# A change to a kernel

A Trainium2 kernel in raw Bass. Each change is traced through the code before it is run; then its result is given, and at the end why.

## The inputs

From the reference program:

~~~python
kernel_name = 'mk_rec_standalone_d1_rec_r8_07e430'
~~~

The reference program's inputs, by name, type and shape:

~~~text
r_dense_x: float32 [2048, 13]
r_sparse_idx: int32 [2048, 26, 4]
L0_rec_emb_tables: float32 [26, 12500, 64]
L0_rec_bot_W0: float32 [512, 13]
L0_rec_bot_b0: float32 [512]
L0_rec_bot_W1: float32 [256, 512]
L0_rec_bot_b1: float32 [256]
L0_rec_bot_W2: float32 [64, 256]
L0_rec_bot_b2: float32 [64]
L0_rec_top_W0: float32 [512, 415]
L0_rec_top_b0: float32 [512]
L0_rec_top_W1: float32 [256, 512]
L0_rec_top_b1: float32 [256]
L0_rec_top_W2: float32 [1, 256]
L0_rec_top_b2: float32 [1]
~~~

## The kernel

This version passes the check below. Lines that stand in the diff are not repeated here, as marked.

~~~python
from contextlib import ExitStack
# ... lines 2 to 52 stand in the diff
        def ps(name, shape):
# ... lines 54 to 533 stand in the diff
    import numpy as np
    import concourse.bacc as bacc
# ... lines 536 to 554 stand in the diff
        "bb0": np.asarray(L0_rec_bot_b0),
# ... lines 556 to 565 stand in the diff
        "tb2": np.asarray(L0_rec_top_b2),
    }
    arrays = {f"in_{name}": np.ascontiguousarray(a) for name, a in arrays.items()}
    nc = bacc.Bacc("TRN2", target_bir_lowering=False, num_devices=1)
    args = [nc.dram_tensor(name, a.shape, mybir.dt.from_np(a.dtype), kind="ExternalInput").ap() for name, a in arrays.items()]
    out = nc.dram_tensor("out_y", (samples, 1), F32, kind="ExternalOutput").ap()
    dlrm_kernel(nc, *args, out)
    return run_bass_kernel_spmd(nc, [arrays], core_ids=[0]).results[0]["out_y"]
~~~

## The check

Each version is built for the chip and then run in the instruction-level simulator with its race detector on. The run must end, and the outputs must be finite and agree with the reference within bounds. A version can fail by a data race, a semaphore race, a deadlock, NaN or inf, wrong values, a read of memory that it has not written, or a refusal by the build. The simulator fills memory that was never written with NaN and refuses most reads of bytes that still belong to an earlier tile. The race detector takes semaphore waits and drains, with what follows from them, as order. Queue order serves between TensorE's matmuls and transposes, except in the row-tile case below; on another engine it does not order a compute instruction's write after an earlier compute instruction's read, whatever the distance. It also counts as data races, when nothing orders them, two engines on one PSUM bank and 32-partition quadrant, reads included; two matmuls from different row tiles of one tiling mode into one bank and quadrant; and two Pool instructions in which different Q7 cores both read or both write the same 16 partitions, the cores being counted from each operand's start partition. A wait on an engine's compute instruction covers its earlier compute instructions. Most reads of SBUF or PSUM bytes last written under another tensor's name are refused, padding included.

## Change 1, to the kernel above

~~~diff
--- before.py
+++ after.py
@@ -2,51 +2,48 @@
 import concourse.bass as bass
 from concourse import mybir
 F32 = mybir.dt.float32
-BF16 = mybir.dt.bfloat16
 I32 = mybir.dt.int32
 ALU = mybir.AluOpType
 ACT = mybir.ActivationFunctionType
 AX = mybir.AxisListType
 P = 128
-Q = 32
-ACT_SAMPLES, DVE_SAMPLES = (0, 1), (2, 3)
-def dlrm_kernel(nc, dense, sparse_idx, emb, bw0, bb0, bw1, bb1, bw2, bb2, tw0x, tw0z, tb0, tw1, tb1, tw2, tb2, out):
-    dense_in, groups, lanes = dense.shape
-    samples, tables, lookups = sparse_idx.shape
+LANES = 128
+FEATURES = 512
+X_AT = 448
+ONE_AT = 447
+def feature_start(pair):
+    if pair == 12:
+        return 0
+    if pair == 11:
+        return 52
+    return 128 + sum(4 * (k + 1) for k in range(pair + 1, 11))
+def dlrm_kernel(nc, dense, sparse_idx, emb, bw0, bb0, bw1, bb1, bw2, bb2, tw0, tw1, tb1, tw2, tb2, out):
+    dense_in, samples = dense.shape
+    _, tables, lookups = sparse_idx.shape
     rows_per_table = emb.shape[1]
     dim = emb.shape[2]
-    assert lanes == P and groups * lanes == samples
     vectors = tables + 1
-    assert 2 * dim == P and vectors <= Q
+    pairs = tables // 2
+    assert pairs == 13 and tables == 2 * pairs and 2 * dim == P
+    assert X_AT + dim == FEATURES and feature_start(0) + 4 <= ONE_AT
     h1, h2 = bw0.shape[1], bw1.shape[2]
-    t1, t2 = tw0x.shape[1], tw1.shape[2]
+    t1, t2 = tw0.shape[2], tw1.shape[2]
     kb1, kb2, kt1, kt2 = h1 // P, h2 // P, t1 // P, t2 // P
     assert kb1 == kt1 == 4 and kb2 == kt2 == 2
-    column_sets = -(-vectors // 4)
-    all_sets = range(column_sets)
-    first_sets, last_sets = range(0, 4), range(4, column_sets)
-    fetched_tables = tables - 1
-    kept = tables - 1
-    pairs = -(-fetched_tables // 2)
-    assert fetched_tables == 2 * pairs - 1 and pairs == 13
-    quads = [range(0, 4), range(4, 8), range(8, 12), range(12, 13)]
-    ids_a, ids_b = 7, pairs - 7
-    turns = 8
-    fours = lanes // turns // 4
-    chunk_rows = 125
-    chunks = rows_per_table // chunk_rows
-    assert chunk_rows * chunks == rows_per_table
-    batch = 5
-    batches = chunks // batch
-    ring = 5
-    early = ring
-    assert batches == 4 * ring
-    pieces = 4
-    piece = chunks // pieces
+    chunks = FEATURES // P
+    groups = -(-samples // LANES)
+    count = [min(LANES, samples - g * LANES) for g in range(groups)]
+    full = samples // LANES
+    spans = [range(b, min(b + 4, groups - 1)) for b in range(0, groups - 1, 4)] + [range(groups - 1, groups)]
+    span_of = {g: b for b, span in enumerate(spans) for g in span}
+    def columns(span):
+        return slice(span[0] * LANES, span[0] * LANES + sum(count[g] for g in span))
+    def width(span):
+        return sum(count[g] for g in span)
+    widest = max(width(span) for span in spans)
+    per_sample = tables * lookups
     emb_rows = emb.rearrange("t r d -> (t r) d")
-    kept_rows = emb[kept].rearrange("(p c) d -> p c d", c=chunks)
-    idx_by_lane = sparse_idx.rearrange("(p g) t l -> p (g t l)", g=groups)
-    per_group = tables * lookups
+    idx_flat = sparse_idx.rearrange("b t l -> b (t l)")
     with ExitStack() as ctx:
         def sb(name, shape, dt=F32):
             return ctx.enter_context(nc.sbuf_tensor(name, shape, dt))
@@ -54,480 +51,288 @@
             return ctx.enter_context(nc.psum_tensor(name, shape, F32))
         def sem(name):
             return ctx.enter_context(nc.semaphore(name))
-        raw_idx = sb("raw_idx", [P, groups * per_group], I32)
-        row_ids = sb("row_ids", [P, tables, lookups], I32)
+        raw_idx = sb("raw_idx", [P, groups, per_sample], I32)
+        row_ids = sb("row_ids", [P, groups, tables, lookups], I32)
         base_int = sb("base_int", [P, tables, lookups], I32)
-        table_base = sb("table_base", [P, tables, lookups])
-        fetched = sb("fetched", [P, pairs, 2, lookups, dim])
-        sums = sb("sums", [P, pairs, 2, dim])
+        table_base = sb("table_base", [P, per_sample])
+        fetched = sb("fetched", [P, 2, tables, lookups, dim])
+        vec = sb("vec", [P, 2, FEATURES + tables * dim])
+        products = sb("products", [P, 2, 2 * tables * dim])
         identity = sb("identity", [P, P])
-        ones = sb("ones", [P, P])
-        zeros = sb("zeros", [P, P], BF16)
-        vec = sb("vec", [dim + 1, lanes, Q])
-        z = sb("z", [P, column_sets, lanes])
-        raw_piece = sb("raw_piece", [chunk_rows, 2, piece, dim])
-        high_mid = sb("high_mid", [chunk_rows, chunks, 2 * dim], BF16)
-        low = sb("low", [chunk_rows, chunks, dim], BF16)
-        row_int = sb("row_int", [chunk_rows, chunks], I32)
-        row_of = sb("row_of", [chunk_rows, chunks])
-        onehot = sb("onehot", [chunk_rows, ring * batch, lookups * lanes], BF16)
-        spread = sb("spread", [P, lookups, lanes])
-        mid_sums = sb("mid_sums", [dim, lookups, lanes])
-        part_sums = sb("part_sums", [dim, 3, lanes])
-        high_mid_sum = sb("high_mid_sum", [dim, lanes])
-        dense_sb = sb("dense_sb", [dense_in + 1, groups * lanes])
+        ones = sb("ones", [1, P])
+        dense_sb = sb("dense_sb", [dense_in + 1, samples])
         bw0_sb = sb("bw0_sb", [dense_in + 1, h1])
         bw1_sb = sb("bw1_sb", [P, kb1, h2])
         bb1_sb = sb("bb1_sb", [P, kb2])
         bw2_sb = sb("bw2_sb", [P, kb2, dim])
-        bb2_sb = sb("bb2_sb", [dim, 1])
-        bh1 = sb("bh1", [P, kb1, lanes])
-        bh2 = sb("bh2", [P, kb2, lanes])
-        tw0x_sb = sb("tw0x_sb", [dim + 1, t1])
-        tw0z_sb = sb("tw0z_sb", [P, column_sets, t1])
+        bb2_sb = sb("bb2_sb", [1, dim])
+        bh1 = sb("bh1", [P, kb1, widest])
+        bh2 = sb("bh2", [P, kb2, samples])
+        tw0_sb = sb("tw0_sb", [P, chunks, t1])
         tw1_sb = sb("tw1_sb", [P, kt1, t2])
         tb1_sb = sb("tb1_sb", [P, kt2])
         tw2_sb = sb("tw2_sb", [P, kt2, 1])
         tb2_sb = sb("tb2_sb", [1, 1])
-        th1 = sb("th1", [P, kt1, lanes])
-        th2 = sb("th2", [P, kt2, lanes])
-        y = sb("y", [1, lanes, groups])
-        pair_ps = ps("pair_ps", [P, 4, lanes])
-        z_ps = [ps(f"z_ps{i}", [P, fours, P]) for i in range(2)]
-        index_ps = ps("index_ps", [P, lookups, lanes])
-        high_mid_ps = ps("high_mid_ps", [P, lookups, lanes])
-        low_ps = ps("low_ps", [P, lookups, lanes])
-        first_ps = ps("first_ps", [P, kt1, lanes])
-        rest_ps = ps("rest_ps", [P, 4, lanes])
+        turned = sb("turned", [P, 2, chunks, widest])
+        th1 = sb("th1", [P, kt1, widest])
+        th2 = sb("th2", [P, kt2, widest])
+        y = sb("y", [1, samples])
+        first_ps = ps("first_ps", [P, 4, 512])
+        second_ps = ps("second_ps", [P, 2, 512])
+        turn_ps = ps("turn_ps", [P, chunks, P])
+        x_ps = ps("x_ps", [P, 512])
         idx_first = sem("idx_first")
         idx_rest = sem("idx_rest")
         bot_loaded = sem("bot_loaded")
         top_loaded = sem("top_loaded")
         base_made = sem("base_made")
-        rows_made = sem("rows_made")
         identity_made = sem("identity_made")
         consts_set = sem("consts_set")
+        pads_set = sem("pads_set")
         ids_ready = sem("ids_ready")
-        gathered = [sem(f"gathered{k}") for k in range(pairs)]
-        reduced = sem("reduced")
-        quad_done = sem("quad_done")
-        quad_copied = sem("quad_copied")
+        gathered = [[sem(f"gathered{s}_{k}") for k in range(pairs)] for s in range(2)]
+        summed = sem("summed")
+        multiplied = sem("multiplied")
+        zreduced = sem("zreduced")
         bot1_done = sem("bot1_done")
         bot1_relu = sem("bot1_relu")
         bot2_done = sem("bot2_done")
         bot2_relu = sem("bot2_relu")
         bot3_done = sem("bot3_done")
         x_ready = sem("x_ready")
-        z_done = sem("z_done")
-        z_copied_act = sem("z_copied_act")
-        z_copied_dve = sem("z_copied_dve")
+        transposed = sem("transposed")
+        turned_made = sem("turned_made")
         top1_done = sem("top1_done")
         top1_relu = sem("top1_relu")
         top2_done = sem("top2_done")
         top2_relu = sem("top2_relu")
         top3_done = sem("top3_done")
         y_ready = sem("y_ready")
-        piece_in = [sem(f"piece_in{i}") for i in range(2)]
-        high_made = sem("high_made")
-        rest_made = sem("rest_made")
-        mid_made = sem("mid_made")
-        low_made = sem("low_made")
-        spread_made = sem("spread_made")
-        index_done = sem("index_done")
-        onehot_made = sem("onehot_made")
-        onehot_used = sem("onehot_used")
-        mid_copied = sem("mid_copied")
-        parts_summed = sem("parts_summed")
-        high_mid_added = sem("high_mid_added")
-        kept_ready = sem("kept_ready")
         stored = sem("stored")
         block = ctx.enter_context(nc.Block())
-        def z_from(turn, r, q, sets):
-            columns = slice(r * Q + 4 * sets[0] + q, r * Q + 4 * sets[-1] + 4, 4)
-            return z_ps[turn % 2][r * Q:(r + 1) * Q, :, columns].rearrange("p n j -> p j n")
-        def z_to(turn, r, q, sets):
-            return z[q * Q:(q + 1) * Q, sets[0]:sets[-1] + 1, turn * 4 * fours + r:(turn + 1) * 4 * fours:4]
         @block.sync
         def _(sp):
-            sp.dma_start(raw_idx[:, 0:per_group], idx_by_lane[:, 0:per_group]).then_inc(idx_first, 16)
-            sp.dma_start(raw_idx[:, per_group:], idx_by_lane[:, per_group:]).then_inc(idx_rest, 16)
-            for n in range(pieces):
-                if n == 2:
-                    sp.dma_start(tw0x_sb[0:dim, :], tw0x).then_inc(top_loaded, 16)
-                    sp.dma_start(tw0x_sb[dim:dim + 1, :], tb0.rearrange("(a n) -> a n", a=1)).then_inc(top_loaded, 16)
-                    sp.dma_start(tw0z_sb[:, :, :], tw0z).then_inc(top_loaded, 16)
-                    sp.dma_start(tw1_sb[:, :, :], tw1).then_inc(top_loaded, 16)
-                    sp.dma_start(tb1_sb[:, :], tb1).then_inc(top_loaded, 16)
-                    sp.dma_start(tw2_sb[:, :, :], tw2).then_inc(top_loaded, 16)
-                    sp.dma_start(tb2_sb[:, :], tb2.rearrange("(a n) -> a n", a=1)).then_inc(top_loaded, 16)
-                if n >= 2:
-                    sp.wait_ge(low_made, n - 1)
-                sp.dma_start(raw_piece[:, n % 2, :, :], kept_rows[:, n * piece:(n + 1) * piece, :]).then_inc(piece_in[n % 2], 16)
-            sp.wait_ge(y_ready, groups)
-            sp.dma_start(out.rearrange("(a n) c -> a (n c)", a=1), y.rearrange("a p g -> a (p g)")).then_inc(stored, 16)
-            sp.wait_ge(stored, 16)
+            sp.dma_start(raw_idx[0:count[0], 0, :], idx_flat[0:LANES, :]).then_inc(idx_first, 16)
+            sp.dma_start(raw_idx[0:LANES, 1:full, :],
+                         idx_flat[LANES:full * LANES, :].rearrange("(g p) n -> p g n", p=LANES)).then_inc(idx_rest, 16)
+            if full < groups:
+                sp.dma_start(raw_idx[0:count[full], full, :], idx_flat[full * LANES:, :]).then_inc(idx_rest, 16)
+            sp.dma_start(tw0_sb[:, :, :], tw0).then_inc(top_loaded, 16)
+            sp.dma_start(tw1_sb[:, :, :], tw1).then_inc(top_loaded, 16)
+            sp.dma_start(tb1_sb[:, :], tb1).then_inc(top_loaded, 16)
+            sp.dma_start(tw2_sb[:, :, :], tw2).then_inc(top_loaded, 16)
+            sp.dma_start(tb2_sb[:, :], tb2.rearrange("(a n) -> a n", a=1)).then_inc(top_loaded, 16)
+            for b, span in enumerate(spans):
+                sp.wait_ge(y_ready, b + 1)
+                sp.dma_start(out[columns(span), :].rearrange("n a -> a n"), y[0:1, columns(span)]).then_inc(stored, 16)
+            sp.wait_ge(stored, 16 * len(spans))
         @block.gpsimd
         def _(pool):
             pool.iota(base_int[:, :, :], pattern=[[rows_per_table, tables], [0, lookups]], base=0,
                       channel_multiplier=0).then_inc(base_made, 1)
             pool.wait_ge(base_made, 1)
-            pool.tensor_copy(table_base[:, :, :], base_int[:, :, :]).then_inc(base_made, 1)
-            pool.iota(row_int[:, :], pattern=[[1, chunks]], base=0, channel_multiplier=chunks).then_inc(rows_made, 1)
-            pool.wait_ge(rows_made, 1)
-            pool.tensor_copy(row_of[:, :], row_int[:, :]).then_inc(rows_made, 1)
+            pool.tensor_copy(table_base[:, :], base_int[:, :, :].rearrange("p t l -> p (t l)")).then_inc(base_made, 1)
             pool.memset(identity[:, :], 0.0).then_inc(identity_made, 1)
             pool.wait_ge(identity_made, 1)
             pool.affine_select(out=identity[:, :], in_=identity[:, :], compare_op=ALU.not_equal, fill=1.0, base=0,
                                pattern=[[-1, P]], channel_multiplier=1).then_inc(identity_made, 1)
-            pool.wait_ge(rows_made, 2)
-            pool.wait_ge(identity_made, 2)
-            def gather(pair_range, end=fetched_tables):
-                for k in pair_range:
-                    for t in range(2 * k, min(2 * k + 2, end)):
+            pool.wait_ge(ids_ready, 1)
+            for g in range(groups):
+                if g == 1:
+                    pool.wait_ge(ids_ready, 2 if full == groups else 3)
+                for k in range(pairs):
+                    if g >= 2:
+                        pool.wait_ge(summed, pairs * (g - 2) + k + 1)
+                    for t in range(2 * k, 2 * k + 2):
                         for l in range(lookups):
                             pool.indirect_dma_start(
-                                out=fetched[:, k, t % 2, l, :], out_offset=None, in_=emb_rows,
-                                in_offset=bass.IndirectOffsetOnAxis(ap=row_ids[:, t, l:l + 1], axis=0),
-                            ).then_inc(gathered[k], 16)
-            pool.wait_ge(ids_ready, 1)
-            gather(range(0, ids_a))
-            pool.wait_ge(ids_ready, 2)
-            gather(range(ids_a, pairs), tables)
-            due_a = pool.alloc_register("due_a")
-            due_b = pool.alloc_register("due_b")
-            pool.reg_mov(due_a, 3)
-            with pool.Fori(1, groups):
-                pool.wait_ge(ids_ready, due_a)
-                pool.reg_add(due_b, due_a, 1)
-                gather(range(0, ids_a))
-                pool.wait_ge(ids_ready, due_b)
-                pool.reg_add(due_a, due_b, 1)
-                gather(range(ids_a, pairs))
+                                out=fetched[0:count[g], g % 2, t, l, :], out_offset=None, in_=emb_rows,
+                                in_offset=bass.IndirectOffsetOnAxis(ap=row_ids[0:count[g], g, t, l:l + 1], axis=0),
+                            ).then_inc(gathered[g % 2][k], 16)
         @block.scalar
         def _(act):
             act.dma_start(bw0_sb[1:dense_in + 1, :], bw0).then_inc(bot_loaded, 16)
             act.dma_start(bw0_sb[0:1, :], bb0.rearrange("(a n) -> a n", a=1)).then_inc(bot_loaded, 16)
-            act.dma_start(dense_sb[1:dense_in + 1, :], dense.rearrange("k g p -> k (g p)")).then_inc(bot_loaded, 16)
+            act.dma_start(dense_sb[1:dense_in + 1, :], dense).then_inc(bot_loaded, 16)
             act.dma_start(bw1_sb[:, :, :], bw1).then_inc(bot_loaded, 16)
             act.dma_start(bb1_sb[:, :], bb1).then_inc(bot_loaded, 16)
             act.dma_start(bw2_sb[:, :, :], bw2).then_inc(bot_loaded, 16)
-            act.dma_start(bb2_sb[:, :], bb2).then_inc(bot_loaded, 16)
-            for n in range(pieces):
-                part = slice(n * piece, (n + 1) * piece)
-                act.wait_ge(piece_in[n % 2], 16 * (n // 2 + 1))
-                act.activation(high_mid[:, part, 0:dim], raw_piece[:, n % 2, :, :], ACT.Copy).then_inc(high_made, 1)
-                act.wait_ge(rest_made, n + 1)
-                act.activation(high_mid[:, part, dim:2 * dim], raw_piece[:, n % 2, :, :], ACT.Copy).then_inc(mid_made, 1)
-            def copy_mid(g):
-                act.wait_ge(onehot_used, batches * g)
-                act.activation(mid_sums[:, :, :], high_mid_ps[dim:P, :, :], ACT.Copy).then_inc(mid_copied, 1)
-            def copy_quads(g, gathers, first_quad, end_quad):
-                for n in range(first_quad, end_quad):
-                    quad = quads[n]
-                    first, count = 2 * quad[0] + 1, len(quad)
-                    act.wait_ge(quad_done, len(quads) * g + (n + 1))
-                    last = act.activation(vec[0:dim, :, first:first + 2 * count:2].rearrange("p b k -> p k b"),
-                                          pair_ps[0:dim, 0:count, :], ACT.Copy)
-                    if 2 * quad[-1] + 1 < gathers:
-                        last = act.activation(vec[0:dim, :, first + 1:first + 2 * count:2].rearrange("p b k -> p k b"),
-                                              pair_ps[dim:P, 0:count, :], ACT.Copy)
-                    last.then_inc(quad_copied, 1)
-            def copy_z(begun, sets):
-                for turn in range(turns):
-                    act.wait_ge(z_done, begun + (turn + 1))
-                    for r in ACT_SAMPLES:
-                        for q in range(4):
-                            last = act.activation(z_to(turn, r, q, sets), z_from(turn, r, q, sets), ACT.Copy)
-                    last.then_inc(z_copied_act, 1)
-            def finish(g):
-                act.wait_ge(top3_done, g + 1)
-                act.activation(y[0:1, :, bass.ds(g, 1)].rearrange("a b g -> a (b g)"), rest_ps[0:1, 3, :],
-                               ACT.Sigmoid, bias=tb2_sb[0:1, 0:1]).then_inc(y_ready, 1)
-            def group(g, gathers):
-                copy_quads(g, gathers, 0, len(quads))
-                copy_mid(g + 1)
-                copy_z(turns * g, all_sets)
-                finish(g)
-            def last_group(g):
-                copy_quads(g, fetched_tables, 0, 2)
-                copy_z(turns * g, first_sets)
-                copy_quads(g, fetched_tables, 2, len(quads))
-                copy_z(turns * (g + 1), last_sets)
-                finish(g)
-            act.wait_ge(top_loaded, 16 * 7)
-            group(0, tables)
-            with act.Fori(1, groups - 1) as g:
-                group(g, fetched_tables)
-            last_group(groups - 1)
+            act.dma_start(bb2_sb[:, :], bb2.rearrange("(a n) -> a n", a=1)).then_inc(bot_loaded, 16)
+            def bottom(b):
+                n = width(spans[b])
+                act.wait_ge(bot1_done, b + 1)
+                act.activation(bh1[:, :, 0:n], first_ps[:, :, 0:n], ACT.Relu).then_inc(bot1_relu, 1)
+                act.wait_ge(bot2_done, b + 1)
+                for m in range(kb2):
+                    last = act.activation(bh2[:, m, columns(spans[b])], second_ps[:, m, 0:n], ACT.Relu,
+                                          bias=bb1_sb[:, m:m + 1])
+                last.then_inc(bot2_relu, 1)
+            def place_x(g):
+                act.wait_ge(bot3_done, g + 1)
+                if g >= 2:
+                    act.wait_ge(zreduced, pairs * (g - 1))
+                    act.wait_ge(transposed, 2 * (g - 1))
+                act.activation(vec[0:count[g], g % 2, X_AT:X_AT + dim], x_ps[0:count[g], 0:dim],
+                               ACT.Relu).then_inc(x_ready, 1)
+            def place_features(g):
+                b = span_of[g]
+                at = slice((g - spans[b][0]) * LANES, (g - spans[b][0]) * LANES + count[g])
+                act.wait_ge(transposed, 2 * g + 1)
+                if b >= 2:
+                    act.wait_ge(top1_done, b - 1)
+                act.activation(turned[:, b % 2, 1:chunks, at], turn_ps[:, 1:chunks, 0:count[g]],
+                               ACT.Copy).then_inc(turned_made, 1)
+                act.wait_ge(transposed, 2 * g + 2)
+                act.activation(turned[:, b % 2, 0, at], turn_ps[:, 0, 0:count[g]], ACT.Copy).then_inc(turned_made, 1)
+            def top(b):
+                n = width(spans[b])
+                act.wait_ge(top1_done, b + 1)
+                act.activation(th1[:, :, 0:n], first_ps[:, :, 0:n], ACT.Relu).then_inc(top1_relu, 1)
+                act.wait_ge(top2_done, b + 1)
+                for m in range(kt2):
+                    last = act.activation(th2[:, m, 0:n], second_ps[:, m, 0:n], ACT.Relu, bias=tb1_sb[:, m:m + 1])
+                last.then_inc(top2_relu, 1)
+                act.wait_ge(top3_done, b + 1)
+                act.activation(y[0:1, columns(spans[b])], first_ps[0:1, 0, 0:n], ACT.Sigmoid,
+                               bias=tb2_sb[0:1, 0:1]).then_inc(y_ready, 1)
+            act.wait_ge(bot_loaded, 16 * 7)
+            bottom(0)
+            place_x(0)
+            place_x(1)
+            for b in range(1, len(spans)):
+                bottom(b)
+            act.wait_ge(top_loaded, 16 * 5)
+            for g in range(groups):
+                place_features(g)
+                if g + 2 < groups:
+                    place_x(g + 2)
+                if g == spans[span_of[g]][-1]:
+                    top(span_of[g])
         @block.vector
         def _(dve):
-            def make_ids(column, half, end=fetched_tables):
-                at = slice(0, 2 * ids_a) if half == 0 else slice(2 * ids_a, end)
-                index = raw_idx[:, bass.ds(column, per_group)].rearrange("p (t l) -> p t l", l=lookups)
-                dve.tensor_tensor(row_ids[:, at, :], index[:, at, :], table_base[:, at, :], ALU.add).then_inc(ids_ready, 1)
-            def spread_indices(column):
-                index = raw_idx[:, bass.ds(column, per_group)].rearrange("p (t l) -> p l t", l=lookups)[:, :, kept:kept + 1]
-                dve.tensor_tensor(spread[:, :, :], index.to_broadcast([P, lookups, lanes]),
-                                  identity[:, :].unsqueeze(1).to_broadcast([P, lookups, lanes]),
-                                  ALU.mult).then_inc(spread_made, 1)
-            def make_onehot(n):
-                for k in range(batch):
-                    c = n * batch + k
-                    last = dve.tensor_scalar(onehot[:, n % ring * batch + k, :],
-                                             index_ps[0:chunk_rows, :, :].rearrange("p l b -> p (l b)"),
-                                             row_of[:, c:c + 1], None, ALU.is_equal)
-                last.then_inc(onehot_made, 1)
-            def reduce(g, k, gathers, next_column):
-                tables_here = min(2, gathers - 2 * k)
-                if k < pairs - 1:
-                    dve.wait_ge(gathered[k], 16 * lookups * 2 * (g + 1))
-                else:
-                    dve.wait_ge(gathered[k], 16 * lookups * (g + 2))
-                dve.tensor_reduce(sums[:, k, 0:tables_here, :],
-                                  fetched[:, k, 0:tables_here, :, :].rearrange("p t l d -> p t d l"),
-                                  AX.X, ALU.add).then_inc(reduced, 1)
-                if next_column is not None and k == ids_a - 1:
-                    make_ids(next_column, 0)
-                if next_column is not None and k == pairs - 1:
-                    make_ids(next_column, 1)
-            def add_parts(g):
-                dve.wait_ge(mid_copied, g)
-                for n, rows in enumerate((high_mid_ps[0:dim, :, :], mid_sums[:, :, :], low_ps[0:dim, :, :])):
-                    last = dve.tensor_reduce(part_sums[:, n, :], rows.rearrange("p l b -> p b l"), AX.X, ALU.add)
-                last.then_inc(parts_summed, 1)
-                dve.wait_ge(parts_summed, g)
-                dve.tensor_tensor(high_mid_sum[:, :], part_sums[:, 0, :], part_sums[:, 1, :], ALU.add).then_inc(high_mid_added, 1)
-                dve.wait_ge(high_mid_added, g)
-                dve.tensor_tensor(vec[0:dim, :, 1 + kept], high_mid_sum[:, :], part_sums[:, 2, :], ALU.add).then_inc(kept_ready, 1)
-            def relu(g, n):
-                if n == "top1":
-                    dve.wait_ge(top1_done, g + 1)
-                    dve.tensor_scalar(th1[:, :, :], first_ps[:, :, :], 0.0, None, ALU.max).then_inc(top1_relu, 1)
-                if n == "top2":
-                    dve.wait_ge(top2_done, g + 1)
-                    for m in range(kt2):
-                        last = dve.tensor_scalar(th2[:, m, :], rest_ps[:, m, :], tb1_sb[:, m:m + 1], 0.0, ALU.add, ALU.max)
-                    last.then_inc(top2_relu, 1)
-                if n == "bot1":
-                    dve.wait_ge(bot1_done, g + 1)
-                    dve.tensor_scalar(bh1[:, :, :], first_ps[:, :, :], 0.0, None, ALU.max).then_inc(bot1_relu, 1)
-                if n == "bot2":
-                    dve.wait_ge(bot2_done, g + 1)
-                    for m in range(kb2):
-                        last = dve.tensor_scalar(bh2[:, m, :], rest_ps[:, m, :], bb1_sb[:, m:m + 1], 0.0, ALU.add, ALU.max)
-                    last.then_inc(bot2_relu, 1)
-                if n == "x":
-                    dve.wait_ge(bot3_done, g + 1)
-                    dve.tensor_scalar(vec[0:dim, :, 0], rest_ps[0:dim, 2, :], bb2_sb[:, 0:1], 0.0, ALU.add,
-                                      ALU.max).then_inc(x_ready, 1)
-            def copy_z(begun, sets):
-                for turn in range(turns):
-                    dve.wait_ge(z_done, begun + (turn + 1))
-                    for r in DVE_SAMPLES:
-                        for q in range(4):
-                            last = dve.tensor_copy(z_to(turn, r, q, sets), z_from(turn, r, q, sets))
-                    last.then_inc(z_copied_dve, 1)
-            def group(g, gathers, prepare):
-                next_column = (g + 1) * per_group
-                def ahead(first, end):
-                    for n in range(first, end) if prepare else ():
-                        dve.wait_ge(onehot_used, batches * g + (batches + n - ring + 1))
-                        make_onehot(n)
-                for k in range(4):
-                    reduce(g, k, gathers, next_column)
-                for k in range(4, 12):
-                    for n in range(early + 2 * (k - 4), min(early + 2 * (k - 4) + 2, batches)):
-                        dve.wait_ge(onehot_used, batches * g + (n - ring + 1))
-                        make_onehot(n)
-                    reduce(g, k, gathers, next_column)
-                if prepare:
-                    spread_indices((g + 2) * per_group)
-                reduce(g, pairs - 1, gathers, next_column)
-                copy_z(turns * g, all_sets)
-                add_parts(g + 1)
-                if prepare:
-                    dve.wait_ge(index_done, g + 2)
-                ahead(0, 2)
-                relu(g, "top1")
-                ahead(2, 3)
-                relu(g, "top2")
-                relu(g + 1, "bot1")
-                ahead(3, 4)
-                relu(g + 1, "bot2")
-                ahead(4, early)
-                relu(g + 1, "x")
-            def last_group(g):
-                for k in range(0, 8):
-                    reduce(g, k, fetched_tables, None)
-                copy_z(turns * g, first_sets)
-                for k in range(8, pairs):
-                    reduce(g, k, fetched_tables, None)
-                copy_z(turns * (g + 1), last_sets)
-                relu(g, "top1")
-                relu(g, "top2")
             dve.wait_ge(base_made, 2)
             dve.wait_ge(idx_first, 16)
-            make_ids(0, 0)
-            make_ids(0, 1, tables)
+            def make_ids(n, first, end):
+                dve.tensor_tensor(row_ids[0:n, first:end, :, :].rearrange("p g t l -> p g (t l)"),
+                                  raw_idx[0:n, first:end, :],
+                                  table_base[0:n, :].unsqueeze(1).to_broadcast([n, end - first, per_sample]),
+                                  ALU.add).then_inc(ids_ready, 1)
+            make_ids(count[0], 0, 1)
             dve.memset(ones[:, :], 1.0)
-            dve.memset(zeros[:, :], 0.0)
-            dve.memset(dense_sb[0:1, :], 1.0)
-            dve.memset(vec[0:dim, :, vectors:Q], 0.0)
-            dve.memset(vec[dim:dim + 1, :, 0], 1.0).then_inc(consts_set, 1)
-            dve.wait_ge(identity_made, 2)
-            dve.wait_ge(idx_rest, 16)
-            spread_indices(per_group)
-            dve.wait_ge(bot_loaded, 16 * 7)
-            relu(0, "bot1")
-            relu(0, "bot2")
-            relu(0, "x")
-            for n in range(pieces):
-                part = slice(n * piece, (n + 1) * piece)
-                raw = raw_piece[:, n % 2, :, :]
-                dve.wait_ge(high_made, n + 1)
-                dve.tensor_tensor(raw, raw, high_mid[:, part, 0:dim], ALU.subtract).then_inc(rest_made, 1)
-                dve.wait_ge(mid_made, n + 1)
-                dve.tensor_tensor(low[:, part, :], raw, high_mid[:, part, dim:2 * dim], ALU.subtract).then_inc(low_made, 1)
-            dve.wait_ge(rows_made, 2)
-            dve.wait_ge(index_done, 1)
-            for n in range(early):
-                make_onehot(n)
-            dve.wait_ge(top_loaded, 16 * 7)
-            group(0, tables, True)
-            with dve.Fori(1, groups - 2) as g:
-                group(g, fetched_tables, True)
-            group(groups - 2, fetched_tables, False)
-            last_group(groups - 1)
+            dve.memset(dense_sb[0:1, :], 1.0).then_inc(consts_set, 1)
+            dve.wait_ge(idx_rest, 16 if full == groups else 32)
+            make_ids(LANES, 1, full)
+            if full < groups:
+                make_ids(count[full], full, groups)
+            dve.memset(vec[:, :, feature_start(11) + 48:P], 0.0)
+            dve.memset(vec[:, :, feature_start(0) + 4:ONE_AT], 0.0)
+            dve.memset(vec[:, :, ONE_AT:ONE_AT + 1], 1.0).then_inc(pads_set, 1)
+            def vectors_of(g, first, end):
+                return vec[0:count[g], g % 2, X_AT + first * dim:X_AT + end * dim].rearrange("p (i d) -> p i d", d=dim)
+            def sum_lookups(g, k):
+                dve.wait_ge(gathered[g % 2][k], 16 * 2 * lookups * (g // 2 + 1))
+                dve.tensor_reduce(vectors_of(g, 2 * k + 1, 2 * k + 3),
+                                  fetched[0:count[g], g % 2, 2 * k:2 * k + 2, :, :].rearrange("p t l d -> p t d l"),
+                                  AX.X, ALU.add).then_inc(summed, 1)
+            def multiply(g, k):
+                n = 2 * k + 2
+                shape = [count[g], 2, n, dim]
+                if k == 0:
+                    dve.wait_ge(x_ready, g + 1)
+                dve.wait_ge(summed, pairs * g + k + 1)
+                dve.tensor_tensor(products[0:count[g], k % 2, 0:2 * n * dim].rearrange("p (t i d) -> p t i d", t=2, d=dim),
+                                  vectors_of(g, 0, n).unsqueeze(1).to_broadcast(shape),
+                                  vectors_of(g, n - 1, n + 1).unsqueeze(2).to_broadcast(shape),
+                                  ALU.mult).then_inc(multiplied, 1)
+            def reduce_products(g, k):
+                n = 2 * k + 2
+                if k == 0 and g >= 2:
+                    dve.wait_ge(transposed, 2 * (g - 1))
+                dve.wait_ge(multiplied, pairs * g + k + 1)
+                dve.tensor_reduce(vec[0:count[g], g % 2, feature_start(k):feature_start(k) + 2 * n],
+                                  products[0:count[g], k % 2, 0:2 * n * dim].rearrange("p (i d) -> p i d", d=dim),
+                                  AX.X, ALU.add).then_inc(zreduced, 1)
+            for g in range(groups):
+                for k in range(pairs):
+                    sum_lookups(g, k)
+                    multiply(g, k)
+                    reduce_products(g, k)
         @block.tensor
         def _(pe):
-            def bottom(g, follows):
+            def bottom(b):
+                n = width(spans[b])
+                if b > 0:
+                    pe.wait_ge(bot2_relu, b)
                 for m in range(kb1):
-                    last = pe.matmul(first_ps[:, m, :], bw0_sb[:, m * P:(m + 1) * P], dense_sb[:, bass.ds(g * lanes, lanes)],
+                    last = pe.matmul(first_ps[:, m, 0:n], bw0_sb[:, m * P:(m + 1) * P], dense_sb[:, columns(spans[b])],
                                      start=True, stop=True)
                 last.then_inc(bot1_done, 1)
-                pe.wait_ge(bot1_relu, g + 1)
-                if follows:
-                    pe.wait_ge(y_ready, g)
+                pe.wait_ge(bot1_relu, b + 1)
                 for m in range(kb2):
                     for k in range(kb1):
-                        last = pe.matmul(rest_ps[:, m, :], bw1_sb[:, k, m * P:(m + 1) * P], bh1[:, k, :],
+                        last = pe.matmul(second_ps[:, m, 0:n], bw1_sb[:, k, m * P:(m + 1) * P], bh1[:, k, 0:n],
                                          start=(k == 0), stop=(k == kb1 - 1))
                 last.then_inc(bot2_done, 1)
-                pe.wait_ge(bot2_relu, g + 1)
+            def make_x(g):
+                at = slice(g * LANES, g * LANES + count[g])
+                if g > 0:
+                    pe.wait_ge(x_ready, g)
                 for k in range(kb2):
-                    last = pe.matmul(rest_ps[0:dim, 2, :], bw2_sb[:, k, :], bh2[:, k, :],
-                                     start=(k == 0), stop=(k == kb2 - 1))
-                last.then_inc(bot3_done, 1)
-            def broadcast_indices(g):
-                pe.wait_ge(spread_made, g)
-                pe.matmul(index_ps[:, :, :].rearrange("p l b -> p (l b)"), ones[:, :],
-                          spread[:, :, :].rearrange("p l b -> p (l b)"), start=True, stop=True).then_inc(index_done, 1)
-            high_mid_out = high_mid_ps[:, :, :].rearrange("p l b -> p (l b)")
-            low_out = low_ps[0:dim, :, :].rearrange("p l b -> p (l b)")
-            both = ((high_mid, high_mid_out), (low, low_out))
-            def add_batch(first_chunk, slot, opens, closes):
-                for k in range(batch):
-                    for weights, rows in both:
-                        w = weights[:, bass.ds(first_chunk + k, 1), :].rearrange("p c d -> p (c d)")
-                        last = pe.matmul(rows, w, onehot[:, slot * batch + k, :],
-                                         start=(opens and k == 0), stop=(closes and k == batch - 1))
-                last.then_inc(onehot_used, 1)
-            def add_round(n, made, opens=False, closes=False):
-                for slot in range(ring):
-                    pe.wait_ge(onehot_made, made + (slot + 1))
-                    add_batch((n * ring + slot) * batch, slot, opens and slot == 0, closes and slot == ring - 1)
-            def transposes(g, n, gathers):
-                if n > 0:
-                    pe.wait_ge(quad_copied, len(quads) * g + n)
-                for k in quads[n]:
-                    pe.wait_ge(reduced, pairs * g + (k + 1))
-                    width = P if 2 * k + 1 < gathers else dim
-                    last = pe.matmul(pair_ps[0:width, k - quads[n][0], :],
-                                     sums[:, k, 0:width // dim, :].rearrange("p t d -> p (t d)"),
-                                     identity[:, :], start=True, stop=True)
-                last.then_inc(quad_done, 1)
-            def gram(begun, sets):
-                for turn in range(turns):
-                    if turn >= 2:
-                        pe.wait_ge(z_copied_act, begun + (turn - 1))
-                        pe.wait_ge(z_copied_dve, begun + (turn - 1))
-                    columns = slice(4 * sets[0], 4 * sets[-1] + 4)
-                    for n in range(fours):
-                        b = 4 * (turn * fours + n)
-                        four = vec[0:dim, b:b + 4, :]
-                        last = pe.matmul(z_ps[turn % 2][:, n, :].rearrange("p (b j) -> p b j", b=4)[:, :, columns],
-                                         four.rearrange("p b i -> p (b i)"), four[:, :, columns],
-                                         start=True, stop=True)
-                    last.then_inc(z_done, 1)
-            def top_first(begun, sets):
-                pe.wait_ge(z_copied_act, begun + turns)
-                pe.wait_ge(z_copied_dve, begun + turns)
-                for m in range(kt1):
-                    if sets[0] == 0:
-                        pe.matmul(first_ps[:, m, :], tw0x_sb[:, m * P:(m + 1) * P], vec[:, :, 0],
-                                  start=(m == 0), stop=False, skip_group_check=True)
-                    for c in sets:
-                        last = pe.matmul(first_ps[:, m, :], tw0z_sb[:, c, m * P:(m + 1) * P], z[:, c, :],
-                                         start=False, stop=(c == column_sets - 1), skip_group_check=True)
-                return last
-            def top_rest(g):
-                pe.wait_ge(top1_relu, g + 1)
+                    pe.matmul(x_ps[0:count[g], 0:dim], bh2[:, k, at], bw2_sb[:, k, :], start=(k == 0), stop=False)
+                pe.matmul(x_ps[0:count[g], 0:dim], ones[0:1, 0:count[g]], bb2_sb[0:1, :], start=False,
+                          stop=True).then_inc(bot3_done, 1)
+            def transposes(g):
+                if g > 0:
+                    pe.wait_ge(turned_made, 2 * g)
+                pe.wait_ge(zreduced, pairs * g + pairs - 2)
+                for c in range(1, chunks):
+                    last = pe.transpose(turn_ps[:, c, 0:count[g]], vec[0:count[g], g % 2, c * P:(c + 1) * P],
+                                        identity[0:count[g], 0:count[g]])
+                last.then_inc(transposed, 1)
+                pe.wait_ge(zreduced, pairs * g + pairs)
+                pe.transpose(turn_ps[:, 0, 0:count[g]], vec[0:count[g], g % 2, 0:P],
+                             identity[0:count[g], 0:count[g]]).then_inc(transposed, 1)
+            def top(b):
+                n = width(spans[b])
+                if b > 0:
+                    pe.wait_ge(y_ready, b)
+                pe.wait_ge(turned_made, 2 * spans[b][-1] + 1)
+                for c in (1, 2, 3, 0):
+                    if c == 0:
+                        pe.wait_ge(turned_made, 2 * spans[b][-1] + 2)
+                    for m in range(kt1):
+                        last = pe.matmul(first_ps[:, m, 0:n], tw0_sb[:, c, m * P:(m + 1) * P], turned[:, b % 2, c, 0:n],
+                                         start=(c == 1), stop=(c == 0))
+                last.then_inc(top1_done, 1)
+                pe.wait_ge(top1_relu, b + 1)
                 for m in range(kt2):
                     for k in range(kt1):
-                        last = pe.matmul(rest_ps[:, m, :], tw1_sb[:, k, m * P:(m + 1) * P], th1[:, k, :],
+                        last = pe.matmul(second_ps[:, m, 0:n], tw1_sb[:, k, m * P:(m + 1) * P], th1[:, k, 0:n],
                                          start=(k == 0), stop=(k == kt1 - 1))
                 last.then_inc(top2_done, 1)
-                pe.wait_ge(top2_relu, g + 1)
+                pe.wait_ge(top2_relu, b + 1)
                 for k in range(kt2):
-                    last = pe.matmul(rest_ps[0:1, 3, :], tw2_sb[:, k, :], th2[:, k, :],
+                    last = pe.matmul(first_ps[0:1, 0, 0:n], tw2_sb[:, k, :], th2[:, k, 0:n],
                                      start=(k == 0), stop=(k == kt2 - 1))
                 last.then_inc(top3_done, 1)
-            def group(g, gathers, prepare):
-                transposes(g, 0, gathers)
-                if gathers < tables:
-                    pe.wait_ge(kept_ready, g)
-                add_round(0, batches * g, opens=True)
-                add_round(1, batches * g + ring)
-                transposes(g, 1, gathers)
-                add_round(2, batches * g + 2 * ring)
-                add_round(3, batches * g + 3 * ring, closes=True)
-                transposes(g, 2, gathers)
-                transposes(g, 3, gathers)
-                if prepare:
-                    broadcast_indices(g + 2)
-                pe.wait_ge(x_ready, g + 1)
-                pe.wait_ge(quad_copied, len(quads) * g + len(quads))
-                gram(turns * g, all_sets)
-                top_first(turns * g, all_sets).then_inc(top1_done, 1)
-                top_rest(g)
-                bottom(g + 1, True)
-            def last_group(g):
-                transposes(g, 0, fetched_tables)
-                transposes(g, 1, fetched_tables)
-                pe.wait_ge(x_ready, g + 1)
-                pe.wait_ge(kept_ready, g)
-                pe.wait_ge(quad_copied, len(quads) * g + 2)
-                gram(turns * g, first_sets)
-                top_first(turns * g, first_sets)
-                transposes(g, 2, fetched_tables)
-                transposes(g, 3, fetched_tables)
-                pe.wait_ge(quad_copied, len(quads) * (g + 1))
-                gram(turns * (g + 1), last_sets)
-                top_first(turns * (g + 1), last_sets).then_inc(top1_done, 1)
-                top_rest(g)
             pe.wait_ge(bot_loaded, 16 * 7)
             pe.wait_ge(consts_set, 1)
-            bottom(0, False)
-            broadcast_indices(1)
-            pe.wait_ge(low_made, pieces)
-            pe.wait_ge(mid_made, pieces)
+            bottom(0)
+            pe.wait_ge(bot2_relu, 1)
+            make_x(0)
+            make_x(1)
+            for b in range(1, len(spans)):
+                bottom(b)
+            pe.wait_ge(bot2_relu, len(spans))
             pe.wait_ge(identity_made, 2)
-            pe.wait_ge(top_loaded, 16 * 7)
-            group(0, tables, True)
-            with pe.Fori(1, groups - 2) as g:
-                group(g, fetched_tables, True)
-            group(groups - 2, fetched_tables, False)
-            last_group(groups - 1)
+            pe.wait_ge(pads_set, 1)
+            pe.wait_ge(top_loaded, 16 * 5)
+            for g in range(groups):
+                transposes(g)
+                if g + 2 < groups:
+                    make_x(g + 2)
+                if g == spans[span_of[g]][-1]:
+                    top(span_of[g])
 def kernel(r_dense_x, r_sparse_idx, L0_rec_emb_tables, L0_rec_bot_W0, L0_rec_bot_b0, L0_rec_bot_W1, L0_rec_bot_b1,
            L0_rec_bot_W2, L0_rec_bot_b2, L0_rec_top_W0, L0_rec_top_b0, L0_rec_top_W1, L0_rec_top_b1, L0_rec_top_W2,
            L0_rec_top_b2):
@@ -536,19 +341,21 @@
     from concourse.bass_utils import run_bass_kernel_spmd
     samples, tables, _ = r_sparse_idx.shape
     dim = L0_rec_emb_tables.shape[2]
-    groups = samples // P
-    vectors = tables + 1
     def transposed(w):
         w = np.asarray(w)
         return w.T.reshape(w.shape[1] // P, P, w.shape[0]).transpose(1, 0, 2)
     def by_partition(b):
         return np.asarray(b).reshape(-1, P).T
     top_w0 = np.asarray(L0_rec_top_W0)
-    top_w0z = np.zeros((P, -(-vectors // 4), top_w0.shape[0]), top_w0.dtype)
-    j, i = np.tril_indices(vectors, k=-1)
-    top_w0z[Q * (j % 4) + i, j // 4, :] = top_w0[:, dim:].T
+    tw0 = np.zeros((FEATURES, top_w0.shape[0]), top_w0.dtype)
+    tw0[X_AT:X_AT + dim] = top_w0[:, :dim].T
+    tw0[ONE_AT] = np.asarray(L0_rec_top_b0)
+    for j in range(1, tables + 1):
+        k = (j - 1) // 2
+        at = feature_start(k) + ((j - 1) % 2) * (2 * k + 2)
+        tw0[at:at + j] = top_w0[:, dim + j * (j - 1) // 2:dim + j * (j + 1) // 2].T
     arrays = {
-        "dense": np.asarray(r_dense_x).reshape(P, groups, -1).transpose(2, 1, 0),
+        "dense": np.asarray(r_dense_x).T,
         "sparse_idx": np.asarray(r_sparse_idx),
         "emb": np.asarray(L0_rec_emb_tables),
         "bw0": np.asarray(L0_rec_bot_W0).T,
@@ -556,10 +363,8 @@
         "bw1": transposed(L0_rec_bot_W1),
         "bb1": by_partition(L0_rec_bot_b1),
         "bw2": transposed(L0_rec_bot_W2),
-        "bb2": np.asarray(L0_rec_bot_b2).reshape(-1, 1),
-        "tw0x": top_w0[:, :dim].T,
-        "tw0z": top_w0z,
-        "tb0": np.asarray(L0_rec_top_b0),
+        "bb2": np.asarray(L0_rec_bot_b2),
+        "tw0": tw0.reshape(FEATURES // P, P, -1).transpose(1, 0, 2),
         "tw1": transposed(L0_rec_top_W1),
         "tb1": by_partition(L0_rec_top_b1),
         "tw2": transposed(L0_rec_top_W2),
~~~

### Trace

1. The diff in order.
 - Constants: `FEATURES = 512`, `X_AT = 448`, `ONE_AT = 447`, `feature_start`. BF16 and the one-hot path go.
 - Shapes: `groups`, `count`, `full`, `spans`, `widest`.
 - SBUF: `vec` [P,2,2176], `products` [P,2,3328], two-slot `fetched`, `turned`, wider `bh1`/`th1`/`th2`.
 - PSUM: `first_ps` [P,4,512], `second_ps` [P,2,512], `turn_ps` [P,4,128], `x_ps` [P,512].
 - Semaphores: `pads_set`, 26 `gathered`, `summed`, `multiplied`, `zreduced`, `transposed`, `turned_made`.
 - sync, gpsimd, scalar, vector and tensor programs are rewritten as Python loops.
 - Host: `tw0` is packed by feature position and `dense` is transposed.

2. Space. PSUM per partition: 8192 + 4096 + 2048 + 2048 = 16384 bytes, exactly 8 banks. So `first_ps` is banks 0-3, `second_ps` 4-5, `turn_ps` bank 6, `x_ps` bank 7. All four `turn_ps` chunks (4 * 128 * 4 = 2048 bytes) lie in one bank. In SBUF `vec` takes 17408, `products` 26624, `turned` 16384, and `fetched` 13312 per lookup. The old `index_ps` held lookups * 128 columns of one matmul, so lookups is at most 4 and `fetched` at most 53248. The sample count is 2048, and the samples-sized buffers grow by a few bytes per sample; the total, about 197 KiB, stays under about 208 KiB.

3. Feature layout. Pair 12 covers 0..52, pair 11 covers 52..100, and the memset fills 100..128. Pair 10 starts at 128 with length 44, pair 9 at 172, and pair 0 at 128 + 4*(2+...+11) = 388, ending at 392. The memset fills 392..447, the one is at 447, and x occupies 448..512. Vectors 0..26 end at 448 + 27*64 = 2176. No column is unwritten before a transpose.

4. Weights. `multiply(g, k)` has n = 2k+2 and forms v_i * v_(n-1+t). For t=0, j = 2k+1 and i runs through j itself; `tw0[at:at+j]` leaves the square at zero weight. For t=1, j = 2k+2 and all n entries are used. The host offset `((j - 1) % 2) * (2 * k + 2)` agrees. Values are right.

5. Operand form of `multiply`: three free dims on each of three patterns, all starting at partition 0. The Trainium skill's scalar-operand page names the tensor_tensor layout as three 3-D patterns, and partitions are carried apart from them. Legal.

6. Does `products` suffer a write after a read? `multiply(g, 2)` reuses slot 0, read by `reduce_products(g, 0)`. Between them `multiply(g, 1)` waits `summed` at 13g+2, whose instruction is issued after that reduce and so covers it. At the group edge slot 0 is read by pair 12 and rewritten by pair 0 of the next group; `dve.wait_ge(summed, pairs * g + k + 1)` covers the reduce there too.

7. Gathers. For g >= 2 pool waits `summed` at 13(g-2)+k+1 before refilling slot g%2. Each `gathered[s][k]` then carries one group at a time, with total 32*lookups*(g//2+1). This matches the vector wait. `ids_ready` is 1, then 2 (3 with a partial group), as waited. `table_base` and the index loads are waited before `make_ids`.

8. `vec` vectors written by `sum_lookups(g, ..)` follow `multiply(g-2, ..)` reads; the vector engine waited on `multiplied` in every reduce of g-2. x of slot g%2 is rewritten after `zreduced` 13(g-1) and `transposed` 2(g-1). Features are rewritten after `transposed` 2(g-1). All ordered.

9. Bottom path. `bottom(1)` waits `bot2_relu` 1. `second_ps` is rewritten after that same wait. `bh1` is rewritten by scalar only after it passed `bot2_done` of the previous span. `make_x(g)` waits `x_ready` g, so `x_ps` is free, and `bh2` is covered by `bot2_relu`. `ones` and row 0 of `dense_sb` are covered by `consts_set`. No fault.

10. `transposes(0)` and `place_features(0)`. PE first waits `zreduced` 11, writes chunks 1..3 of `turn_ps`, and raises `transposed` to 1. It then waits only `pe.wait_ge(zreduced, pairs * g + pairs)`, that is 13, and writes `turn_ps[:, 0, 0:count[g]]`. Scalar waits `transposed` at `2 * g + 1` = 1 and reads `turn_ps[:, 1:chunks, 0:count[g]]`. Is the chunk-0 write ordered with that read? The bytes are disjoint, but both accesses use bank 6 on all four quadrants.

11. Search for an order. `zreduced` 13 comes from vector, whose waits in group 0 are on `gathered`, `x_ready` 1, `summed` and `multiplied`. None depends on `turned_made` 1. The scalar read waits only for `transposed` 1, not 2. `turned_made` is next waited by PE at the start of `transposes(1)`, or in `top`, after the chunk-0 write. Nothing orders the pair in either direction. The PSUM page of the Trainium skill says a TensorE write and a ScalarE read on one bank and quadrant collide even at disjoint columns. The check counts this as a data race.

12. Middle trip g=5: scalar reads after `transposed` 11, PE writes chunk 0 after `zreduced` 78; `turned_made` 10 covers only group 4. The same gap holds, and again at the last group. Slow vector work between `zreduced` 11 and 13 may separate them in time, but supplies no order.

13. Remaining places. In `top(b)`, `turned` is waited through `turned_made`, and the b%2 reuse through `top1_done` b-1. `th1`, `th2` and `first_ps` are guarded by `top2_done`, the relu semaphores and `y_ready`. PE and scalar run the groups in the same sequence, x being made two groups ahead, so no wait cycle appears. Every output store waits `y_ready`.

14. Weighing: the build appears clean, values and termination hold, and the one fault is the unordered chunk-0 transpose against the scalar copy of chunks 1..3 in the `turn_ps` bank. It exists in every group on every schedule for an order-based detector. The forecast is a data race by PSUM bank conflict.

Verdict before the run: it fails with a data race (chance of passing: 4 in 100).

### Result

The version failed with a data race.

~~~text
PsumBankConflict: PSUM bank conflict (core 0): PE WRITE(turn_ps) and the earlier Activation READ(turn_ps) both use PSUM bank 6, partitions 0-31, and nothing orders them: the earlier instruction is Activation instruction #25 and engine PE is only synchronized with Activation instructions through #24.
Prior Instruction I-5297 : ACT Activation wait:S[transposed]>=1 out=[dt.float32@turned_set+512:[[4096, 128], [512, 3], [1, 128]]] in=[dt.float32@turn_ps_set+128:[[512, 128], [1, 384]], 0, 1, 0] func=ActivationFunctionType.Copy  update:S[turned_made]++1
Current Instruction I-6839 :  PE Matmult wait:S[zreduced]>=13 out=[dt.float32@turn_ps_set:[[512, 128], [1, 128]]] in=[dt.float32@identity_set:[[128, 128], [1, 128]], dt.float32@vec_set:[[4352, 128], [1, 128]]] start_tensor_calc=True stop_tensor_calc=True is_transpose=True tile_size=(128, 128) tile_position=(0, 0)  update:S[transposed]++1
~~~

## Trying a fix

Steps 10 and 11 found this: I-6839, waiting only for zreduced 13, is the chunk-0 transpose; I-5297 is the chunks-1..3 copy, Activation #25, while PE has synchronized through #24. PE needs a wait for turned_made at 2g+1 before every chunk-0 transpose.

~~~diff
--- before.py
+++ after.py
@@ -291,4 +291,5 @@
                 last.then_inc(transposed, 1)
                 pe.wait_ge(zreduced, pairs * g + pairs)
+                pe.wait_ge(turned_made, 2 * g + 1)
                 pe.transpose(turn_ps[:, 0, 0:count[g]], vec[0:count[g], g % 2, 0:P],
                              identity[0:count[g], 0:count[g]]).then_inc(transposed, 1)
~~~

The count 2g+1 is raised by the copy of chunks 1..3, so the chunk-0 write follows that read in every group; the next increment needs transposed 2g+2 and comes later still. The copy needs only transposed 2g+1 and an earlier top1_done, so no cycle forms. No space is added. The other banks are guarded by relu, x_ready and y_ready waits; a hidden fault past this point is the remaining risk. Chance of passing: 91 in 100.

The patched version passed the check.

The run confirms that the one added wait gives the detector its order at every chunk-0 transpose. The patched version was not run on a chip. The patch cures the fault and gives up the overlap of that transpose with the copy of chunks 1 to 3. The forecast's "The copy needs only" leaves out the queue: where there is a group g+1, `place_x(g + 1)` comes first, with waits on `bot3_done` and, from g=1, on `zreduced` and `transposed`; after the last group of a span, that span's `top` comes first too. All these waits are met by work that does not need the chunk-0 transpose of group g. No other place needs mending.

## Why change 1 failed

The deciding rule, from the PSUM page and the stated check, is bank × quadrant, not bytes. Before the change, `pair_ps` also held four transposed blocks in 2048 bytes, but PE wrote a whole quad before raising `quad_done`, and `pe.wait_ge(quad_copied, len(quads) * g + n)` held the next quad back until the copies were done.

A chip can be harmed: by the PSUM page, an overlapping TensorE write and ScalarE read raise `PSUM_COLLISION`, and the reader mostly gets wrong data. Overlap is likely where Vector has run ahead and `zreduced` is already met when PE arrives; this was not run.

The trace in hindsight. The forecast was right, and by the right cause. Steps 10 and 11 decided it, and both hold. Recounted: 8192 + 4096 + 2048 + 2048 = 16384 bytes of PSUM; feature starts 128, 172 and 388; for g=5, `transposed` 11, `zreduced` 78 and `turned_made` 10. The result settles the doubt raised in step 10, whether disjoint columns of one bank need an order. The message shows group 0 only; the same gap in later groups, step 12, rests on the code, and the patched version, which passed, waits in every group. Step 2's SBUF total, about 197 KiB for 2048 samples, stays under about 208 KiB, and the build accepted the allocation; the strides 4096 and 512 in the message confirm a `widest` of 512.

To carry over. When a PSUM tile is handed over in parts, with one semaphore count per part, check whether the parts share a bank and a 32-partition quadrant. If they do, and producer and consumer are different engines, the producer's write of the later part must be ordered against the consumer's read of the earlier part, even where their columns are disjoint.
